# Moving the second row tile's down-projection from the next block's attention phase into the FFN loop, beside the first tile

A Trainium2 kernel in raw Bass, reviewed for correctness before it was run.

## The reference

~~~python
import numpy as np
import jax
import jax.numpy as jnp
def _softmax(x, axis=-1):
    return jax.nn.softmax(x, axis=axis)
def _gelu(x):
    return jax.nn.gelu(x, approximate=True)
def _silu(x):
    return jax.nn.silu(x)
def _sigmoid(x):
    return jax.nn.sigmoid(x)
def _layernorm(x, axis=-1, eps=1e-05):
    m = jnp.mean(x, axis=axis, keepdims=True)
    v = jnp.var(x, axis=axis, keepdims=True)
    return (x - m) / jnp.sqrt(v + eps)
def _scatter_add(tgt, idx, src, axis=0):
    return tgt.at[idx].add(src)
def _segment_sum(src, seg, n):
    return jax.ops.segment_sum(src, seg, n)
kernel_name = 'mk_xattn_ffn_d1_seqx_r2_1772a6'
def setup_inputs(seed: int=0):
    np.random.seed(seed)
    _w = jnp.asarray
    def _rec_inputs():
        import jax
        import jax.numpy as jnp
        _rk = jax.random.key(seed)
        x = -0.0002928 + 1 * jax.random.normal(jax.random.fold_in(_rk, 1), (4, 2048, 512), jnp.float32)
        _lenS = 2048 - jax.random.randint(jax.random.fold_in(_rk, 7), (4,), 0, max(1, 2048 // 4) + 1, jnp.int32)
        _lenS2 = 154 - jax.random.randint(jax.random.fold_in(_rk, 8), (4,), 0, max(1, 154 // 4) + 1, jnp.int32)
        _ctx_1024P = jax.random.normal(jax.random.fold_in(_rk, 11), (4, 16, 512), jnp.float32)
        _ctx_1024c = jax.random.dirichlet(jax.random.fold_in(_rk, 511), 0.3 * jnp.ones((16,), jnp.float32), (4, 154))
        _ctx_1024t = jnp.einsum('bsk,bkd->bsd', _ctx_1024c, _ctx_1024P)
        _ctx_1024t = _ctx_1024t * jax.lax.rsqrt(jnp.mean(jnp.square(_ctx_1024t)) + 1e-12) * 0.953939
        ctx_1024 = -1.39393e-06 + 0.999914 * (_ctx_1024t + 0.3 * jax.random.normal(jax.random.fold_in(_rk, 611), (4, 154, 512), jnp.float32))
        return (x, ctx_1024)
    x, ctx_1024 = _rec_inputs()
    def _L0_xattn_setup():
        import jax, jax.numpy as jnp
        import numpy as np
        import math
        B, T, D = (2, 1024, 512)
        H = 16
        KV = 8
        NREP = H // KV
        DH = D // H
        DEPTH = 12
        LAMBDA_INIT = 0.8 - 0.6 * math.exp(-0.3 * DEPTH)
        EPS = 1e-05
        key = jax.random.key(seed)
        ks = jax.random.split(key, 9)
        s = 0.02
        return {'q': jax.random.normal(ks[0], (B, T, D), jnp.float32), 'k': jax.random.normal(ks[1], (B, T, D), jnp.float32), 'v': jax.random.normal(ks[2], (B, T, D), jnp.float32), 'Wq': jax.random.normal(ks[3], (2 * H * DH, D), jnp.float32) * s, 'Wk': jax.random.normal(ks[4], (2 * KV * DH, D), jnp.float32) * s, 'Wv': jax.random.normal(ks[5], (KV * DH, D), jnp.float32) * s, 'Wo': jax.random.normal(ks[6], (D, D), jnp.float32) * s, 'lam': jnp.asarray(LAMBDA_INIT, jnp.float32), 'g': jnp.ones((D,), jnp.float32)}
    _L0_xattn_all = _L0_xattn_setup()
    _L0_xattn_in = {k: v for k, v in _L0_xattn_all.items() if k in ('Wq', 'Wk', 'Wv', 'Wo', 'lam', 'g')}
    del _L0_xattn_all
    def _L0_ffn_setup():
        import jax, jax.numpy as jnp
        import numpy as np
        LN_EPS = 1e-05
        def layer_norm(x, g, b):
            mu = jnp.mean(x, axis=-1, keepdims=True)
            var = jnp.mean(jnp.square(x - mu), axis=-1, keepdims=True)
            return (x - mu) * jax.lax.rsqrt(var + LN_EPS) * g + b
        def ternary_quant(w):
            scale = 1.0 / jnp.clip(jnp.mean(jnp.abs(w)), 1e-05)
            wq = jnp.clip(jnp.round(w * scale), -1.0, 1.0) / scale
            return w + jax.lax.stop_gradient(wq - w)
        key = jax.random.key(seed)
        ks = jax.random.split(key, 3)
        dim, hidden = (512, 2048)
        B, S = (8, 512)
        x = jax.random.normal(ks[0], (B, S, dim), dtype=jnp.float32)
        w1 = jax.random.normal(ks[1], (hidden, dim), dtype=jnp.float32) * 0.02
        w2 = jax.random.normal(ks[2], (dim, hidden), dtype=jnp.float32) * 0.02
        return {'x': x, 'ln1_g': jnp.ones((dim,), jnp.float32), 'ln1_b': jnp.zeros((dim,), jnp.float32), 'w1': w1, 'b1': jnp.zeros((hidden,), jnp.float32), 'ln2_g': jnp.ones((hidden,), jnp.float32), 'ln2_b': jnp.zeros((hidden,), jnp.float32), 'w2': w2, 'b2': jnp.zeros((dim,), jnp.float32)}
    _L0_ffn_all = _L0_ffn_setup()
    _L0_ffn_in = {k: v for k, v in _L0_ffn_all.items() if k in ('ln1_g', 'ln1_b', 'w1', 'b1', 'ln2_g', 'ln2_b', 'w2', 'b2')}
    del _L0_ffn_all
    return {'x': x, 'ctx_1024': ctx_1024, 'L0_xattn_Wq': _L0_xattn_in['Wq'], 'L0_xattn_Wk': _L0_xattn_in['Wk'], 'L0_xattn_Wv': _L0_xattn_in['Wv'], 'L0_xattn_Wo': _L0_xattn_in['Wo'], 'L0_xattn_lam': _L0_xattn_in['lam'], 'L0_xattn_g': _L0_xattn_in['g'], 'L0_ffn_ln1_g': _L0_ffn_in['ln1_g'], 'L0_ffn_ln1_b': _L0_ffn_in['ln1_b'], 'L0_ffn_w1': _L0_ffn_in['w1'], 'L0_ffn_b1': _L0_ffn_in['b1'], 'L0_ffn_ln2_g': _L0_ffn_in['ln2_g'], 'L0_ffn_ln2_b': _L0_ffn_in['ln2_b'], 'L0_ffn_w2': _L0_ffn_in['w2'], 'L0_ffn_b2': _L0_ffn_in['b2']}
def reference(x, ctx_1024, L0_xattn_Wq, L0_xattn_Wk, L0_xattn_Wv, L0_xattn_Wo, L0_xattn_lam, L0_xattn_g, L0_ffn_ln1_g, L0_ffn_ln1_b, L0_ffn_w1, L0_ffn_b1, L0_ffn_ln2_g, L0_ffn_ln2_b, L0_ffn_w2, L0_ffn_b2):
    import jax
    import jax.numpy as jnp
    def _L0_xattn_ref(q, k, v, Wq, Wk, Wv, Wo, lam, g):
        import jax, jax.numpy as jnp
        import numpy as np
        import math
        B, T, D = (2, 1024, 512)
        H = 16
        KV = 8
        NREP = H // KV
        DH = D // H
        DEPTH = 12
        LAMBDA_INIT = 0.8 - 0.6 * math.exp(-0.3 * DEPTH)
        EPS = 1e-05
        bsz, tgt_len, _ = q.shape
        src_len = k.shape[1]
        qp = q @ Wq.T
        kp = k @ Wk.T
        vp = v @ Wv.T
        q1, q2 = jnp.split(qp, 2, axis=-1)
        k1, k2 = jnp.split(kp, 2, axis=-1)
        q1 = q1.reshape(bsz, tgt_len, H, DH).transpose(0, 2, 1, 3)
        q2 = q2.reshape(bsz, tgt_len, H, DH).transpose(0, 2, 1, 3)
        k1 = k1.reshape(bsz, src_len, KV, DH).transpose(0, 2, 1, 3)
        k2 = k2.reshape(bsz, src_len, KV, DH).transpose(0, 2, 1, 3)
        vh = vp.reshape(bsz, src_len, KV, DH).transpose(0, 2, 1, 3)
        k1 = jnp.repeat(k1, NREP, axis=1)
        k2 = jnp.repeat(k2, NREP, axis=1)
        vh = jnp.repeat(vh, NREP, axis=1)
        scaling = 1.0
        s1 = jnp.einsum('bhtd,bhsd->bhts', q1, k1) * scaling
        s2 = jnp.einsum('bhtd,bhsd->bhts', q2, k2) * scaling
        w1 = jax.nn.softmax(s1.astype(jnp.float32), axis=-1).astype(q.dtype)
        w2 = jax.nn.softmax(s2.astype(jnp.float32), axis=-1).astype(q.dtype)
        w = w1 - lam * w2
        attn = jnp.einsum('bhts,bhsd->bhtd', w, vh)
        attn = attn.transpose(0, 2, 1, 3).reshape(bsz, tgt_len, D)
        rms = jax.lax.rsqrt(jnp.mean(attn * attn, axis=-1, keepdims=True) + EPS)
        attn = attn * rms * g
        attn = attn * (1.0 - LAMBDA_INIT)
        return attn @ Wo.T
    def _L0_ffn_ref(x, ln1_g, ln1_b, w1, b1, ln2_g, ln2_b, w2, b2):
        import jax, jax.numpy as jnp
        import numpy as np
        LN_EPS = 1e-05
        def layer_norm(x, g, b):
            mu = jnp.mean(x, axis=-1, keepdims=True)
            var = jnp.mean(jnp.square(x - mu), axis=-1, keepdims=True)
            return (x - mu) * jax.lax.rsqrt(var + LN_EPS) * g + b
        def ternary_quant(w):
            scale = 1.0 / jnp.clip(jnp.mean(jnp.abs(w)), 1e-05)
            wq = jnp.clip(jnp.round(w * scale), -1.0, 1.0) / scale
            return w + jax.lax.stop_gradient(wq - w)
        h = layer_norm(x, ln1_g, ln1_b)
        h = jnp.einsum('bsd,hd->bsh', h, ternary_quant(w1)) + b1
        h = jax.nn.gelu(h, approximate=False)
        h = layer_norm(h, ln2_g, ln2_b)
        out = jnp.einsum('bsh,dh->bsd', h, ternary_quant(w2)) + b2
        return out
    x = x + _L0_xattn_ref(_layernorm(x, axis=-1), ctx_1024, ctx_1024, L0_xattn_Wq, L0_xattn_Wk, L0_xattn_Wv, L0_xattn_Wo, L0_xattn_lam, L0_xattn_g)
    x = x + _L0_ffn_ref(_layernorm(x, axis=-1), L0_ffn_ln1_g, L0_ffn_ln1_b, L0_ffn_w1, L0_ffn_b1, L0_ffn_ln2_g, L0_ffn_ln2_b, L0_ffn_w2, L0_ffn_b2)
    return x
_drawn_inputs = setup_inputs
def setup_inputs(seed=0):
    import zlib
    import numpy as np
    out = dict(_drawn_inputs(seed))
    spreads = {'L0_xattn_g': (1.0, 0.6),
     'L0_ffn_ln1_g': (1.0, 0.2),
     'L0_ffn_ln1_b': (0.0, 0.1),
     'L0_ffn_b1': (0.0, 0.1),
     'L0_ffn_ln2_g': (1.0, 0.2),
     'L0_ffn_ln2_b': (0.0, 0.1),
     'L0_ffn_b2': (0.0, 0.1)}
    factors = {}
    for name, (base, spread) in spreads.items():
        noise = np.random.default_rng([zlib.crc32(name.encode()), seed]).standard_normal(out[name].shape)
        drawn = base * np.exp(spread * noise) if base else spread * noise
        out[name] = jnp.asarray(drawn.astype(out[name].dtype))
    for name, factor in factors.items():
        out[name] = (out[name] * factor).astype(out[name].dtype)
    return out
~~~

## The kernel before

This version passed the check below.

Parts that the change does not touch are left out, as marked.

~~~python
import math
from contextlib import ExitStack
import concourse.bass as bass
from concourse import mybir
F32 = mybir.dt.float32
F16 = mybir.dt.float16
ALU = mybir.AluOpType
ACT = mybir.ActivationFunctionType
AX = mybir.AxisListType
P = 128
D = 512
KD = D // P
BATCH, T, S = 4, 2048, 154
H, KV, DH = 16, 8, 32
HID = 2048
JH = HID // P
TB = 512
TT = TB // P
NBLK = BATCH * T // TB
BLK_PER_BATCH = T // TB
UNITS = 2 * H
KUNITS = 2 * KV
QM = UNITS * DH // P
UPT = P // DH
SR = S - P
SPAD = P + DH
STK = 3 * DH
STKM = STK + 3
MSCALE = 64.0
WSCALE = 256.0
LOG_PSCALE = math.log(1024.0)
VSCALE = 16.0
VC = DH + 1
EPS = 1e-5
LAMBDA_INIT = 0.8 - 0.6 * math.exp(-0.3 * 12)
UPB = 3
TBLK = -(-UNITS // UPB)
NT = TT * TBLK
ORDER = [m for p in range(QM // 2) for m in (p, p + QM // 2)]
ATTEND = [(w[0], int(w[1:] or 0)) for w in (
    "c e1 k14 k15 e2 g y0 y1 s0 l0 q0 s1 l1 q1 s2 v0 l2 h1 s3 v1 l3 h2 t0 y2 z0 z1 s4 v2 l4 q2 z2 s5 v3 l5 q3 t1 s6 v4 l6 h3 "
    "s7 v5 l7 h4 v6 t2 y3 z3 v7").split()]
LATE = {("e", 1): (1, 0, 8), ("e", 2): (1, 8, JH),
        ("h", 1): (2, 0, 8), ("h", 2): (2, 8, JH), ("h", 3): (3, 0, 8), ("h", 4): (3, 8, JH)}
QATT, QEARLY = 4, 7
FLAG = 3
NG = 3
def tokens(text):
    return [(w[0], int(w[1:])) for w in text.split()]
PE_PROLOGUE = tokens("x0 q0 q1 q2 a0 q3 m0 q4 m1 q5 t0 t1 m2 q6 t2 m3 q7 t3 m4 t4 t5 m5 t6 t7 m6 t8 t9 m7 t10 t11 m8 t12 t13 "
                     "m9 t14 t15 m10 n0")
DVE_PROLOGUE = tokens("x0 a0 t0 t1 t2 t3 m0 t4 t5 m1 t6 t7 m2 t8 m3 t9 t10 m4 t11 m5 t12 t13 m6 t14 t15 m7 m8 m9 m10 n0 n1")
ACT_PROLOGUE = tokens("x0 q0 q1 a0 q2 s0 q3 q4 q5 t0 t1 q6 t2 q7 t3 t4 t5 t6 t7 t8 t9 t10 t11 t12 t13 t14 t15")
POOL_PROLOGUE = tokens("q0 q1 p0 q2 q3 p1 q4 q5 p2 q6 q7 p3")
FIRST = tokens("r1 w0 b0 s0 l0 w1 s1 x1 l1 w2 q0 s2 v0 l2 w3 w4 s3 v1 l3 w5 t0 q1 s4 v2 l4 w6 s5 v3 l5 w7 w8 t1 q2 u12 u13 s6 v4 l6 "
               "w9 u14 u15 s7 v5 l7 q3 v6 t2 v7")
SIGNED_IN_FIRST = 10
ROUNDED_AHEAD, SIGNS_AHEAD = 3, 2
ROUNDER = 1.5 * 2.0 ** 23
W1_ORDER = (6,) + tuple(n for n in range(16) if n != 6)
W1_CUTS, W2_PIECES = (0, 4, 8, 10, 14, 16), 4
W_PIECES = len(W1_CUTS) - 1 + W2_PIECES
LOADS_AT = {14: (0,), 15: (1,), 16: (2, 3), 17: (4, 5), 18: (6,), 19: (7,), 20: (8,)}
SUMS_BY_ACT, SUMS_BY_DVE = {17: 0, 19: 2, 20: 4, 22: 5, JH * 2: 7}, {JH * 2: 1, JH * 2 + 1: 3, JH * 2 + 2: 6, JH * 2 + 3: 8}
VECTORS_AT = (1, 2, 3, 5, 6, 7, 8)
MAXIMA_AT = (4, 4, 4, 2, 4, 2, 4, 2, 4, 2, 4, 2, 4, 2, 0, 0)
TLAST = JH - 3
PAIR = 2 * UPT
QDMA = 3 * UPT * 16
def key_unit(slot):
    u = UPT * ORDER[slot // UPT] + slot % UPT
    return u // H * KV + (u % H) // (H // KV)
def maxima_beside(j):
    first = sum(MAXIMA_AT[:j])
    return list(range(first, first + MAXIMA_AT[j]))
def wait(eng, sem, c, per, k):
    if isinstance(c, int) and c * per + k <= 0:
        return
    eng.wait_ge(sem, c * per + k)
def wait_rows(eng, by_engines, by_dma, c):
    if c < 2:
        wait(eng, by_engines, c, TT, TT)
    else:
        wait(eng, by_dma, c - 2, 16 * TT, 16 * TT)
def build(nc, x, ctx, wq, wk, wv, wo, lam, g, ln1_g, ln1_b, w1, b1, ln2_g, ln2_b, w2, b2, out):
    x_blk = x.rearrange("b t d -> (b t) d").rearrange("(c s p) d -> c p s d", s=TT, p=P)
    out_blk = out.rearrange("b t d -> (b t) d").rearrange("(c s p) d -> c p s d", s=TT, p=P)
    k_store = nc.dram_tensor("k_store", (STKM, KUNITS, BATCH, SPAD), F16, kind="Internal").ap()
    v_store = nc.dram_tensor("v_store", (BATCH, P, 2 * (KV * DH + QM // 2 * P)), F16, kind="Internal").ap()
    VM = KV * DH
    with ExitStack() as es:
        def sb(name, shape, dt):
            return es.enter_context(nc.sbuf_tensor(name, shape, dt))
        def sem(name):
            return es.enter_context(nc.semaphore(name))
        ps = es.enter_context(nc.psum_tensor("ps", [P, 8, 512], F32))
        B_SREST, B_Q, B_O, B_L = 4, 5, 6, 7
        def row_bank(c, tb):
            return (B_O, B_L, 0, 1)[tb % row_banks(c)]
        def row_banks(c):
            return 4 if c else 2
        def ffn_bank(tt):
            return (2, 3, B_Q, B_Q)[tt]
        def upper_banks(c, gi):
            return slice(2, 5) if gi or c == 0 else slice(5, 8)
        def query_bank(c, n):
            if c == 0:
                return TT - 1 if n % 2 else B_Q
            if c == 1 and n == 0:
                return B_Q
            return (B_L, B_Q, B_Q, B_Q, B_L, 0, 1, 0)[n]
        B_H = 4
        wqT_hi, wqT_lo = sb("wqT_hi", [P, KD, 2 * H * DH], F16), sb("wqT_lo", [P, KD, 2 * H * DH], F16)
        woT_hi, woT_lo = sb("woT_hi", [P, KD, D], F16), sb("woT_lo", [P, KD, D], F16)
        w1T, w2T = sb("w1T", [P, KD, HID], F16), sb("w2T", [P, JH, D], F16)
        ident, ident16 = sb("ident", [P, P], F32), sb("ident16", [P, P], F16)
        rounder = sb("rounder", [P, 1], F32)
        ones = sb("ones", [P, P], F32)
        neghalf = sb("neghalf", [P, TT], F32)
        neglam = sb("neglam", [P, 1], F32)
        vec_src = [(b1, JH), (ln2_g, JH), (ln2_b, JH), (g, KD), (ln1_g, KD), (ln1_b, KD)]
        NV = sum(n for _, n in vec_src)
        vec_cols = sb("vec_cols", [P, NV], F32)
        vec_at = [sum(n for _, n in vec_src[:i]) for i in range(len(vec_src))]
        bias1, g2_col, b2ln_col, g_col, g1_col, b1ln_col = (
            vec_cols[:, at:at + n] for at, (_, n) in zip(vec_at, vec_src))
        wabs, wmean = sb("wabs", [P, 2, len(W1_CUTS) - 1], F32), sb("wmean", [P, 2], F32)
        wtotal = sb("wtotal", [P, 2], F32)
        wscale, wstep = sb("wscale", [P, 2], F32), sb("wstep", [P, 2], F32)
        b1ln16 = sb("b1ln16", [P, KD, 2], F16)
        g2_row, out_const = sb("g2_row", [P, D], F32), sb("out_const", [P, D], F32)
        k_att = sb("k_att", [P, KUNITS, SPAD], F16)
        MR = QM // 2 * UPT
        v_att = sb("v_att", [P, KV * (VC + DH) + MR * (VC + DH)], F16)
        v_main = v_att[:, 0:KV * VC].rearrange("p (h c) -> p h c", c=VC)
        v_main_lo = v_att[:, KV * VC:KV * (VC + DH)].rearrange("p (h c) -> p h c", c=DH)
        v_rest = v_att[:, KV * (VC + DH):KV * (VC + DH) + MR * VC].rearrange("p (m i c) -> p m i c", i=UPT, c=VC)
        v_rest_lo = v_att[:, KV * (VC + DH) + MR * VC:].rearrange("p (m i c) -> p m i c", i=UPT, c=DH)
        stack_raw = sb("stack_raw", [P, UNITS * TB // 2], F32)
        stack = stack_raw[:].bitcast(F16).rearrange("p (u t) -> p u t", u=UNITS)
        ctxT = stack_raw[:, 0:KD * BATCH * S].rearrange("p (k b s) -> p k b s", k=KD, b=BATCH)
        o1 = KD * BATCH * S
        wkT = stack_raw[:, o1:o1 + KD * D].rearrange("p (k n) -> p k n", k=KD)
        wvT = stack_raw[:, o1 + KD * D:o1 + KD * (D + VM)].rearrange("p (k n) -> p k n", k=KD)
        o2 = o1 + KD * (D + VM)
        NSTG = 5
        stage = stack_raw[:, o2:o2 + NSTG * D].rearrange("p (n d) -> p n d", n=NSTG)
        ARENA = 2 * 5 * TB + 3 * TT * D + JH * TB - TT * D
        arena = sb("arena", [P, ARENA], F32)
        cut = [0]
        def part(words):
            cut[0] += words
            assert cut[0] <= ARENA
            return arena[:, cut[0] - words:cut[0]]
        probs_raw = part(2 * 5 * TB)
        probs = probs_raw.rearrange("p (b n t) -> p b n t", b=2, n=5)
        x_in = probs_raw[:, 0:TT * D].rearrange("p (s d) -> p s d", s=TT)
        negmax = probs_raw[:, 6 * TB:6 * TB + TT * UNITS].rearrange("p (t u) -> p t u", t=TT)
        negmax16 = probs_raw[:, 6 * TB + TT * UNITS:6 * TB + TT * (UNITS + P // 2)].bitcast(F16).rearrange(
            "p (t e u) -> p t e u", t=TT, u=UNITS)
        def x_split(tt):
            at = 4 * TB + tt * D if tt < 2 else 8 * TB + (tt - 2) * D
            return probs_raw[:, at:at + D].bitcast(F16).rearrange("p (e d) -> p e d", e=2)
        xrows16 = part(KD * TB).bitcast(F16).rearrange("p (e k t) -> p e k t", e=2, k=KD)
        x_res_raw = part(TT * D)
        x_res = x_res_raw.rearrange("p (s d) -> p s d", s=TT)
        gg_raw = part(JH * TB)
        gg16 = gg_raw.bitcast(F16).rearrange("p (j e t) -> p j e t", j=JH, e=2)
        q32 = sb("q32", [P, 2, TB], F32)
        p16 = sb("p16", [P, 2, 5, TB], F16)
        p16_raw = p16[:].rearrange("p a b t -> p (a b t)").bitcast(F32)
        ln2_rows, pick = p16_raw[0:4, 2 * P:2 * P + D], p16_raw[0:4, 0:2 * P].rearrange("p (e n) -> p e n", e=2)
        rows16 = sb("rows16", [P, 2, KD, TB], F16)
        x_in0 = rows16[:].rearrange("p e k t -> p (e k t)").bitcast(F32).rearrange("p (s d) -> p s d", s=TT)
        attn16 = rows16[:].rearrange("p e k t -> p (e k t)").rearrange("p (k e t) -> p k e t", k=KD, e=2)
        q16 = sb("q16", [P, 2, 2, 2, TB], F16)
        q_pair = [q16[:, 0], q16[:, 1]]
        attn_raw = sb("attn_raw", [P, 9 * TB], F32)
        o_norm = [attn_raw[:, n * TB:(n + 1) * TB] for n in range(2)]
        attn = o_norm[1].rearrange("p (t d) -> p t d", t=TT)
        attn_nat = attn_raw[:, 2 * TB:3 * TB].bitcast(F16).rearrange("p (e t) -> p e t", e=2)
        p_split = [p16[:], attn_raw[:, 3 * TB:8 * TB].bitcast(F16).rearrange("p (e n t) -> p e n t", e=2, n=5)]
        cut16 = 8 * TB + 4 * JH
        attn_stats = attn_raw[:, cut16:cut16 + TT * KD * 6].rearrange("p (t m s) -> p t m s", t=TT, m=KD)
        cut16 += TT * KD * 6
        l_inv = attn_raw[:, cut16:cut16 + 2 * TT * UPT].rearrange("p (e b u) -> p e b u", e=2, b=2)
        cut16 += 2 * TT * UPT
        attn_mv = attn_raw[:, cut16:cut16 + 2 * TT].rearrange("p (t s) -> p t s", t=TT)
        attn_meansq = attn_raw[:, cut16 + 2 * TT:cut16 + 3 * TT]
        xhat = attn_raw[:, 0:TT * D].rearrange("p (s d) -> p s d", s=TT)
        gelu_t = attn_raw[:, 0:NG * TB].rearrange("p (b t) -> p b t", b=NG)
        gsq_t = attn_raw[:, NG * TB:2 * NG * TB].rearrange("p (b t) -> p b t", b=NG)
        acc = attn_raw[:, 2 * NG * TB:(2 * NG + 2) * TB].rearrange("p (e t) -> p e t", e=2)
        row_words = sb("row_words", [P, TB // 2], F32)
        negmaxT = row_words[0:2 * UNITS, 0:TB // 2].bitcast(F16)
        signs = attn_raw[:, 0:8 * TB].bitcast(F16).rearrange("p (n t) -> p n t", n=16)
        sign_first = g2_row[:].bitcast(F16).rearrange("p (n t) -> p n t", n=2)
        k16 = attn_raw[:, 0:KV * BATCH * SPAD // 2].bitcast(F16).rearrange(
            "p (m e b s) -> p m e b s", m=KUNITS // UPT, e=2, b=BATCH)
        vec_rows = row_words[0:NV, 0:P]
        v_new = [attn_raw[:, at:at + 3 * TB // 2] for at in (6 * TB, 15 * TB // 2, 0, 3 * TB // 2)]
        v_first, v_second = attn_raw[:, 6 * TB:], attn_raw[:, 0:3 * TB]
        bias_sums = attn_raw[:, 8 * TB:8 * TB + 4 * JH].rearrange("p (e j) -> p e j", e=2)
        krows, kshift = k_att[0:2], k_att[0:3]
        stack_ones = p16[0:UNITS, 1, 4, :]
        ln2_16 = sb("ln2_16", [P, 2, 2, JH], F16)
        stats = sb("stats", [P, 2, TT, 6], F32)
        gate = sb("gate", [P, 1], F32)
        table = sb("table", [P, 2], F32)
# ... lines 210 to 257 left out
        s_ht, s_ht_hi, s_ht_lo = sem("h_transposed"), sem("h_hi"), sem("h_lo")
        s_f1, s_gelu, s_gsq, s_gg_hi, s_gg_lo, s_acc = (sem(n) for n in (
            "hidden", "gelu", "gelu_square", "gelu_hi", "gelu_lo", "gelu_summed"))
        s_f2, s_sums, s_gln, s_rstd4, s_const = (sem(n) for n in (
# ... lines 262 to 269 left out
        N_KV_TILES = 2 * BATCH + D // P + VM // P
        KGRP = [(m, pair) for m in range(KUNITS * DH // P) for pair in range(BATCH // 2)]
        NTERN = 2 * JH
        NVEC = len(vec_src) + 2
        T_KEYS, T_VALUES = 2 * BATCH + D // P, N_KV_TILES + 2
        TERN_BANK = (0, 1, 2, 4)
        def x_bank(c, tt):
            return (B_Q, B_O, B_L, B_Q)[tt] if c else tt
        VEC_AT = N_KV_TILES - 3
# ... lines 279 to 332 left out
        def _(sp):
# ... lines 334 to 415 left out
            def iteration(i):
                ahead, ahead2 = i < NBLK - 1, i < NBLK - 2
                keys_next = ahead and (i + 1) % BLK_PER_BATCH == 0
                if i == 0:
                    for p, (n0, n1) in enumerate(((0, 6), (6, 9), (9, 10))):
# ... lines 421 to 426 left out
                else:
                    for what, n in ATTEND:
                        if what == "z":
                            store(i - 1, n)
                            if n:
                                load_x_res(i, n - 1)
                        elif what == "q" and n % 2 and ahead:
                            stack_queries(i + 1, n // 2, i)
                        elif what == "t":
# ... lines 436 to 444 left out
                if keys_next:
                    load_keys((i + 1) // BLK_PER_BATCH)
                    load_values((i + 1) // BLK_PER_BATCH)
                if ahead:
                    for p in range(QATT // 2 if i else 1, QM // 2):
                        stack_queries(i + 1, p, i)
# ... lines 451 to 472 left out
        def _(pool):
# ... lines 474 to 533 left out
            def iteration(i):
                ahead, ahead2 = i < NBLK - 1, i < NBLK - 2
                for what, n in ATTEND if i else FIRST:
                    if what == "r":
# ... lines 538 to 540 left out
                    elif what == "z" and i:
                        add_constant(i - 1, n)
                    elif what == "q" and ahead:
                        q_lo(i + 1, n)
                power(1, s_var2, s_rstd2, i)
# ... lines 546 to 548 left out
                power_half(i, 1)
                if ahead:
                    q_lo(i + 1, QATT)
                wait(pool, s_xhat2, i, TT, TT)
                if ahead:
                    for n in range(QATT + 1, QM):
                        q_lo(i + 1, n)
# ... lines 556 to 574 left out
        def _(act):
# ... lines 576 to 663 left out
            def gelu(c, j):
# ... lines 665 to 667 left out
                if j >= NG:
                    wait(act, s_acc, c, JH - 1, max(1, j - NG))
                    wait(act, s_gg_lo, c, JH, j - NG + 1)
                act.activation(gelu_t[:, j % NG, :], ps[:, B_H + j % 2, :], ACT.Gelu, bias=bias1[:, j:j + 1],
                               scale=wstep[:, 0:1]).then_inc(s_gelu, 1)
# ... lines 673 to 706 left out
            def iteration(i):
                ahead, ahead2 = i < NBLK - 1, i < NBLK - 2
                for what, n in ATTEND if i else FIRST:
                    if what == "s":
# ... lines 711 to 715 left out
                    elif what == "x":
                        x_hi(n)
                    elif what == "q" and ahead:
                        q_hi(i + 1, n)
                attn_hi(i, KD - 1)
# ... lines 721 to 724 left out
                if ahead2:
                    ln1_rows(i + 2, range(TT))
                    x_rows_hi(i + 2, range(TT))
                if ahead:
                    for n in range(QATT, QEARLY):
                        q_hi(i + 1, n)
                h_hi(i)
                if ahead:
                    for n in range(QEARLY, QM):
                        q_hi(i + 1, n)
# ... lines 735 to 738 left out
            for what, n in ACT_PROLOGUE:
                if what == "s":
                    for ahead in range(SIGNS_AHEAD):
                        ternary_sign(ahead)
                elif what == "t":
                    ternary_copy(n)
# ... lines 745 to 753 left out
        def _(dve):
# ... lines 755 to 1029 left out
            def gelu_lo(c, j):
                wait(dve, s_gg_hi, c, JH, j + 1)
                dve.scalar_tensor_tensor(gg16[:, j, 1, :], gelu_t[:, j % NG, :], g2_col[:, j:j + 1],
                                         gg16[:, j, 0, :], ALU.mult, ALU.subtract).then_inc(s_gg_lo, 1)
            def gelu_norm(c):
                G = 4
# ... lines 1036 to 1063 left out
            def iteration(i):
                ahead, ahead2 = i < NBLK - 1, i < NBLK - 2
                if i == 0:
                    for n in range(ROUNDED_AHEAD):
# ... lines 1068 to 1096 left out
                for j in range(JH):
                    beside = maxima_beside(j) if ahead else []
                    row_maxima(i + 1, beside[:2])
                    gelu_lo(i, j)
                    if i == 0:
                        output_vectors(j)
                    row_maxima(i + 1, beside[2:])
                    if ahead and j == TLAST:
                        split_maxima(i + 1)
                if ahead:
                    copy_maxima(i + 1)
            setup()
# ... lines 1109 to 1129 left out
        def _(pe):
# ... lines 1131 to 1199 left out
                ins.then_inc(s_bias, 1)
            def output_vectors(j):
                if j == VECTORS_AT[1]:
                    pe.wait_ge(s_l2, 2)
                    for n in range(JH):
                        ins = pe.matmul(ps[0:4, 3, :], ln2_16[:, :, :, n].rearrange("p e h -> p (e h)"), w2T[:, n, :],
                                        start=(n == 0), stop=(n == JH - 1))
                    ins.then_inc(s_lnrow, 1)
                elif j in (VECTORS_AT[3], VECTORS_AT[5]):
                    e = int(j == VECTORS_AT[5])
                    if e:
                        pe.wait_ge(s_rows, 1)
                    else:
                        pe.wait_ge(s_lncopy, 1)
                        pe.wait_ge(s_pick, 3)
                    pe.matmul(ps[:, 3, :], pick[:, e, :], ln2_rows, start=True, stop=True).then_inc(s_spread, 1)
            def split_product(dst, w_hi, w_lo, r_hi, r_lo, first, last):
                pe.matmul(dst, w_hi, r_hi, start=first, stop=False)
                pe.matmul(dst, w_hi, r_lo, start=False, stop=False)
                return pe.matmul(dst, w_lo, r_hi, start=False, stop=last)
            def x_transposes(c, tts=range(TT)):
                for tt in tts:
                    wait(pe, s_xt_lo, c, TT, 1 if c and tt == 3 else 0)
                    wait(pe, s_xhat1, c, TT, tt + 1)
                    rows = (x_in if c >= 2 else x_in0)[:, tt, :]
                    for k in range(KD):
                        ins = pe.transpose(ps[:, x_bank(c, tt), k * P:(k + 1) * P], rows[:, k * P:(k + 1) * P], ident[:])
                    ins.then_inc(s_xt, 1)
            def queries(c, n):
                m = ORDER[n]
                wait_rows(pe, s_xt_lo, s_xd, c)
                if c == 0:
                    if n >= 2:
                        wait(pe, s_q32, c, QM, n - 1)
                elif n < 2 and c >= 2:
                    wait(pe, s_p, c - 1, 2 * QM, 2)
                elif n == 1:
                    wait(pe, s_q32, c, QM, n)
                elif 2 <= n < 4:
                    wait(pe, s_q32, c, QM, n)
                    if n == 2 and c >= 2:
                        wait(pe, s_y, c - 2, TT, 3)
                elif n == 4:
                    wait(pe, s_norm, c - 1, QM, QM)
                elif 5 <= n < 7:
                    wait(pe, s_mid, c - 1, TT, n - 4)
                elif n == 7:
                    wait(pe, s_q32, c, QM, 6)
                for k in range(KD):
                    cols = slice(m * P, (m + 1) * P)
                    ins = split_product(ps[:, query_bank(c, n), :], wqT_hi[:, k, cols], wqT_lo[:, k, cols], xrows16[:, 0, k, :],
                                        xrows16[:, 1, k, :], k == 0, k == KD - 1)
                ins.then_inc(s_q, 1)
            def row_scores(c, tb):
                b, tt = divmod(tb, TT)
                u0, u1 = UPB * b, min(UPB * b + UPB, UNITS)
                if tb == 0:
                    pe.wait_ge(s_katt, 16 * (c // BLK_PER_BATCH + 1))
                p = (u1 - 1) // PAIR
                if tt == 0 and (b == 0 or p > (u0 - 1) // PAIR):
                    wait_stacked(pe, c, p % 2, p // 2 + 1)
                if tb >= row_banks(c):
                    wait(pe, s_tmax, c, NT, tb - row_banks(c) + (2 - tb % 2 if c else 1))
                elif tb == 2:
                    wait(pe, s_q32, c, QM, QM)
                for w, u in enumerate(range(u0, u1)):
                    ins = pe.matmul(ps[:, row_bank(c, tb), w * S:(w + 1) * S], stack[0:STK, u, tt * P:(tt + 1) * P],
                                    k_att[0:STK, key_unit(u), 0:S], start=True, stop=True)
                ins.then_inc(s_t, 1)
            def transpose_maxima(c):
                wait(pe, s_nmlo, c, 1, 1)
                for tt in range(TT):
                    ins = pe.transpose(ps[:, B_O, 0:TB // 2].bitcast(F16)[:, tt * P:(tt + 1) * P],
                                       negmax16[:, tt, :, :].rearrange("p e u -> p (e u)"), ident16[:])
                ins.then_inc(s_nmt, 1)
            def scores(c, gi):
                if gi == 0:
                    wait(pe, s_nmst, c, 32, 32)
                    if c == 0:
                        pe.wait_ge(s_ternC, JH)
                        pe.wait_ge(s_sone_row, 16)
                    if c:
                        wait(pe, s_gelu, c - 1, JH, JH)
                    if 0 < c < NBLK - 1:
                        wait_rows(pe, s_xt_lo, s_xd, c + 1)
                elif gi == 1 and c:
                    wait(pe, s_p, c, 2 * QM, 1)
                    wait(pe, s_gln, c - 1, 1, 1)
                    wait(pe, s_y, c - 1, TT, 2)
                else:
                    wait(pe, s_p, c, 2 * QM, 2 * gi)
                upper = upper_banks(c, gi).start
                for i in range(UPT):
                    u = UPT * gi + i
                    ins = pe.matmul(ps[:, i if i < 2 else upper + i - 2, :], k_att[0:STKM, key_unit(u), 0:P], stack[0:STKM, u, :], start=True, stop=True)
                    if i == 1:
                        ins.then_inc(s_s, 1)
                for i in range(UPT):
                    u = UPT * gi + i
                    ins = pe.matmul(ps[DH * i:DH * i + DH, upper + 2, :], k_att[0:STKM, key_unit(u), P:SPAD],
                                    stack[0:STKM, u, :], start=True, stop=True)
                ins.then_inc(s_s, 1)
            def values(c, gi):
                mp, split = ORDER[gi] % (QM // 2), p_split[gi % 2]
                wait(pe, s_p_lo, c, QM, gi + 1)
                wait(pe, s_norm, c, QM, gi)
                if gi == 0:
                    pe.wait_ge(s_vatt, 64 * (c // BLK_PER_BATCH + 1))
                    if c == 0:
                        wait(pe, s_xt_lo, 1, TT, TT)
                    elif c < NBLK - 1:
                        wait(pe, s_q32, c + 1, QM, 1)
                for tt in range(TT):
                    cols = slice(tt * P, (tt + 1) * P)
                    o = ps[:, B_O + tt // 2, tt % 2 * UPT * VC:(tt % 2 + 1) * UPT * VC].rearrange("p (i c) -> p i c", c=VC)
                    pe.matmul(o, split[:, 0, 4, cols], v_rest[:, mp, :, :], start=(tt % 2 == 0), stop=False)
                    pe.matmul(o, split[:, 1, 4, cols], v_rest[:, mp, :, :], start=False, stop=False)
                    pe.matmul(o[:, :, 0:DH], split[:, 0, 4, cols], v_rest_lo[:, mp, :, :], start=False, stop=False)
                    for i in range(UPT):
                        kv = (UPT * mp + i) // (H // KV)
                        pe.matmul(o[:, i, :], split[:, 0, i, cols], v_main[:, kv, :], start=False, stop=False)
                        pe.matmul(o[:, i, :], split[:, 1, i, cols], v_main[:, kv, :], start=False, stop=False)
                        ins = pe.matmul(o[:, i, 0:DH], split[:, 0, i, cols], v_main_lo[:, kv, :], start=False,
                                        stop=(tt % 2 == 1 and i == UPT - 1))
                ins.then_inc(s_pv, 1)
            def out_projection(c, tt, pairs):
                wait(pe, s_attT, c, 16 * KD, 16 * (pairs[-1] + 1))
                cols = slice(tt * P, (tt + 1) * P)
                for k in pairs:
                    ins = split_product(ps[:, tt, :], attn16[:, k, 0, cols], attn16[:, k, 1, cols], woT_hi[:, k, :],
                                        woT_lo[:, k, :], k == 0, k == KD - 1)
                if pairs[-1] == KD - 1:
                    ins.then_inc(s_wo, 1)
            def h_transposes(c):
                if c == 0:
                    pe.wait_ge(s_w2, 16 * JH)
                if c < NBLK - 1:
                    wait(pe, s_q32, c + 1, QM, 5)
                else:
                    wait(pe, s_y, c - 1, TT, TT)
                for tt in range(TT):
                    wait(pe, s_xhat2, c, TT, tt + 1)
                    for k in range(KD):
                        ins = pe.transpose(ps[:, B_H + k, tt * P:(tt + 1) * P], xhat[:, tt, k * P:(k + 1) * P], ident[:])
                ins.then_inc(s_ht, 1)
            def hidden(c, j):
                if j >= 2:
                    wait(pe, s_gelu, c, JH, j - 1)
                for k in range(KD):
                    if j == 0:
                        wait(pe, s_ht_lo, c, KD, k + 1 if k else 2)
                    for e in range(2):
                        ins = pe.matmul(ps[:, B_H + j % 2, :], w1T[:, k, j * P:(j + 1) * P], rows16[:, e, k, :],
                                        start=(k == 0 and e == 0), stop=(k == KD - 1 and e == 1))
                ins.then_inc(s_f1, 1)
            def ffn_late(c, tt, js):
                for j in js:
                    if j == 0 and tt == 2:
                        wait(pe, s_p, c + 1, 2 * QM, 2)
                        if c + 2 < NBLK:
                            wait(pe, s_q32, c + 2, QM, 2)
                    elif j == 0 and tt == 3:
                        wait(pe, s_y, c, TT, tt)
                        if c + 2 < NBLK:
                            wait(pe, s_q32, c + 2, QM, 4)
                    elif tt == 1:
                        wait(pe, s_gg_lo, c, JH, j + 1)
                    for e in range(2):
                        ins = pe.matmul(ps[:, ffn_bank(tt), :], gg16[:, j, e, tt * P:(tt + 1) * P], w2T[:, j, :],
                                        start=(j == 0 and e == 0), stop=(j == JH - 1 and e == 1))
                if js[-1] == JH - 1:
                    ins.then_inc(s_f2, 1)
            def ffn_step(c, j, banks):
                wait(pe, s_gg_lo, c, JH, j + 1)
                for tt, bank in enumerate(banks):
                    for e in range(2):
                        ins = pe.matmul(ps[:, bank, :], gg16[:, j, e, tt * P:(tt + 1) * P], w2T[:, j, :],
                                        start=(j == 0 and e == 0), stop=(j == JH - 1 and e == 1))
                    if j == JH - 1:
                        ins.then_inc(s_f2, 1)
            def gelu_sums(c):
                wait(pe, s_acc, c, JH - 1, JH - 1)
                wait(pe, s_gelu, c, JH, JH - 1)
                for e in range(2):
                    for tt in range(TT):
                        ins = pe.matmul(ps[:, B_H, e * TT + tt:e * TT + tt + 1], acc[:, e, tt * P:(tt + 1) * P],
                                        ones[:, 0:1], start=True, stop=True)
                ins.then_inc(s_sums, 1)
            def iteration(i):
                ahead, ahead2 = i < NBLK - 1, i < NBLK - 2
                for what, n in ATTEND if i else FIRST:
                    if what == "s":
                        scores(i, n)
                    elif what == "b":
                        bias_vector()
                    elif what == "x":
                        pe.wait_ge(s_bias, 2)
                        x_transposes(n)
                    elif what == "v":
                        if n == QM - 1:
                            wait(pe, s_p, i, 2 * QM, 2 * QM)
                            for tt in range(TT):
                                out_projection(i, tt, (0,))
                        values(i, n)
                    elif (what, n) in LATE and i:
                        tt, j0, j1 = LATE[what, n]
                        ffn_late(i - 1, tt, range(j0, j1))
                    elif what == "c" and i:
                        transpose_maxima(i)
                    elif what == "k" and i:
                        ffn_step(i - 1, n, (2,))
                    elif what == "g" and i:
                        gelu_sums(i - 1)
                    elif what == "q" and ahead:
                        queries(i + 1, n)
                for pairs in ((1, 2), (3,)):
                    for tt in range(TT):
                        out_projection(i, tt, pairs)
                if ahead:
                    for n in range(QATT, QEARLY):
                        queries(i + 1, n)
                h_transposes(i)
                if ahead:
                    for n in range(QEARLY, QM):
                        queries(i + 1, n)
                banks = (2,) if ahead else range(TT)
                for j in range(JH):
                    beside = maxima_beside(j) if ahead else []
                    hidden(i, j)
                    if i == 0:
                        output_vectors(j)
                    for tb in beside[:2]:
                        row_scores(i + 1, tb)
                    if j >= FLAG:
                        ffn_step(i, j - FLAG, banks)
                    for tb in beside[2:]:
                        row_scores(i + 1, tb)
                for j in range(JH - FLAG, JH - 2 if ahead else JH):
                    if j == JH - 1:
                        gelu_sums(i)
                    ffn_step(i, j, banks)
            setup()
            for what, n in PE_PROLOGUE:
                if what == "t":
                    ternary(n)
                elif what == "x":
                    x_transposes(n)
                elif what == "q":
                    queries(0, n)
                elif what == "a":
                    weight_totals()
                elif what == "b":
                    bias_vector()
                elif what == "m":
                    for tt in range(TT):
                        row_scores(0, n * TT + tt)
                elif what == "n":
                    transpose_maxima(0)
            for i in range(NBLK):
                iteration(i)
    return nc
_INS = ["x", "ctx_1024", "L0_xattn_Wq", "L0_xattn_Wk", "L0_xattn_Wv", "L0_xattn_Wo", "L0_xattn_lam", "L0_xattn_g",
        "L0_ffn_ln1_g", "L0_ffn_ln1_b", "L0_ffn_w1", "L0_ffn_b1", "L0_ffn_ln2_g", "L0_ffn_ln2_b", "L0_ffn_w2",
        "L0_ffn_b2"]
def kernel(**inputs):
    import numpy as np
    import concourse.bacc as bacc
    from concourse.bass_utils import run_bass_kernel_spmd
    nc = bacc.Bacc("TRN2", target_bir_lowering=False, num_devices=1, dynamic_dma_scratch_size=4096)
    arrays, args = {}, []
    for name in _INS:
        a = np.ascontiguousarray(inputs[name])
        if a.ndim == 0:
            a = a.reshape(1)
        arrays[f"in_{name}"] = a
        args.append(nc.dram_tensor(f"in_{name}", a.shape, mybir.dt.from_np(a.dtype), kind="ExternalInput").ap())
    out = nc.dram_tensor("out", (BATCH, T, D), F32, kind="ExternalOutput").ap()
    build(nc, *args, out)
    return run_bass_kernel_spmd(nc, [arrays], core_ids=[0]).results[0]["out"]
~~~

## The change

In every block but the last, the second FFN matmul for row tile 1 used to run late, in the next block's attention phase, through the `e1` and `e2` tokens. The change accumulates tile 1 together with tile 0 inside the hidden-layer loop, using banks 2 and 3 in `ffn_step`, and finishes both with `k14` and `k15`. This fills TensorE while it waits for GELU results and shortens the critical start of the next block's attention phase. Tiles 2 and 3 stay late.

~~~diff
--- before.py
+++ after.py
@@ -37,12 +37,11 @@
 TBLK = -(-UNITS // UPB)
 NT = TT * TBLK
 ORDER = [m for p in range(QM // 2) for m in (p, p + QM // 2)]
 ATTEND = [(w[0], int(w[1:] or 0)) for w in (
-    "c e1 k14 k15 e2 g y0 y1 s0 l0 q0 s1 l1 q1 s2 v0 l2 h1 s3 v1 l3 h2 t0 y2 z0 z1 s4 v2 l4 q2 z2 s5 v3 l5 q3 t1 s6 v4 l6 h3 "
+    "c k14 k15 g y0 y1 s0 l0 q0 s1 l1 q1 s2 v0 l2 h1 s3 v1 l3 h2 t0 y2 z0 z1 s4 v2 l4 q2 z2 s5 v3 l5 q3 t1 s6 v4 l6 h3 "
     "s7 v5 l7 h4 v6 t2 y3 z3 v7").split()]
-LATE = {("e", 1): (1, 0, 8), ("e", 2): (1, 8, JH),
-        ("h", 1): (2, 0, 8), ("h", 2): (2, 8, JH), ("h", 3): (3, 0, 8), ("h", 4): (3, 8, JH)}
+LATE = {("h", 1): (2, 0, 8), ("h", 2): (2, 8, JH), ("h", 3): (3, 0, 8), ("h", 4): (3, 8, JH)}
 QATT, QEARLY = 4, 7
 FLAG = 3
 NG = 3
 def tokens(text):
@@ -1361,10 +1360,8 @@
                     elif j == 0 and tt == 3:
                         wait(pe, s_y, c, TT, tt)
                         if c + 2 < NBLK:
                             wait(pe, s_q32, c + 2, QM, 4)
-                    elif tt == 1:
-                        wait(pe, s_gg_lo, c, JH, j + 1)
                     for e in range(2):
                         ins = pe.matmul(ps[:, ffn_bank(tt), :], gg16[:, j, e, tt * P:(tt + 1) * P], w2T[:, j, :],
                                         start=(j == 0 and e == 0), stop=(j == JH - 1 and e == 1))
                 if js[-1] == JH - 1:
@@ -1406,9 +1403,9 @@
                         ffn_late(i - 1, tt, range(j0, j1))
                     elif what == "c" and i:
                         transpose_maxima(i)
                     elif what == "k" and i:
-                        ffn_step(i - 1, n, (2,))
+                        ffn_step(i - 1, n, (2, 3))
                     elif what == "g" and i:
                         gelu_sums(i - 1)
                     elif what == "q" and ahead:
                         queries(i + 1, n)
@@ -1421,9 +1418,9 @@
                 h_transposes(i)
                 if ahead:
                     for n in range(QEARLY, QM):
                         queries(i + 1, n)
-                banks = (2,) if ahead else range(TT)
+                banks = (2, 3) if ahead else range(TT)
                 for j in range(JH):
                     beside = maxima_beside(j) if ahead else []
                     hidden(i, j)
                     if i == 0:
~~~

## The check

The check is the build for the chip, then a run in the instruction-level simulator with its race detector on. The run must end, and the outputs must be finite and agree with the reference within bounds. The ways it can end:

A. it passes
B. a data race: two accesses to the same memory (SBUF, PSUM or DRAM) that nothing orders, a PSUM bank conflict among them
C. a semaphore race: a wait that different increments can meet, or an increment or clear that is not ordered with a wait and can change what the wait sees
D. deadlock or hang: instructions wait on each other for ever, whether the build finds the cycle, the simulator stops, or the run times out
E. NaN or inf turns up in an output or on the way
F. wrong values: finite, but they differ from the reference by more than the check allows
G. a read of memory that was never written or still holds another tile's data, or an access out of bounds
H. the build refuses the kernel: no space, an operand or instruction that the hardware rules do not allow, or a check of the builder such as low-precision accumulation
I. the chip stops the program with an error

## The review, before the run

**What moves.** In every block but the last, bank 3 now holds an open accumulation group. It runs from `ffn_step(i, 0, (2, 3))`, issued at loop step j = 3, until `k15` in the next block. Before, bank 3 was first written by the FFN at `e1`, after the whole hidden loop. Every other user of bank 3 inside that longer window has to be checked.

**Bank 3 users beside the FFN.**
- `out_projection` with tt = 3 writes bank 3. Its reader feeds the residual, then `xhat`, then `h_transposes` and `hidden`. `ffn_step` needs GELU results that descend from these, so the two are ordered.
- `row_scores(i + 1, …)` uses `(B_O, B_L, 0, 1)` for c ≥ 1, `hidden` uses 4 and 5, and later-block queries use 7, 5, 0 and 1. None touches bank 3.
- `scores` with gi = 1 takes banks 2 to 4 and waits `s_y` for two tiles of the previous block. Safe.
- `query_bank(0, n)` uses `TT - 1` = 3, but only in the prologue.
- `output_vectors(j)` runs in the same loop when i == 0. It writes `ps[0:4, 3, :]` at j = 2 and `ps[:, 3, :]` at j = 5 and j = 7. This collides.

**Block 0, step by step.** `VECTORS_AT` is (1, 2, 3, 5, 6, 7, 8). TensorE takes entries 1, 3 and 5, that is j = 2, 5 and 7. The Vector side also calls `output_vectors(j)`, after `gelu_lo(i, j)`. Its body is not shown, but the alternation and the semaphores `s_lnrow`, `s_lncopy`, `s_spread` and `s_rows` put its evacuations at j = 3, 6 and 8.

At j = 2 TensorE fills `ps[0:4, 3, :]` and raises `s_lnrow`. At j = 3 it issues `hidden(0, 3)`, row scores 12 and 13, and then `ffn_step(0, 0, (2, 3))`, which writes all of bank 3 with `start=True`.

The waits before that write are:
- `s_gelu` ≥ 2;
- `s_tmax` ≥ 10, which DVE meets at its j = 2;
- `s_gg_lo` ≥ 1.

None says that the row in bank 3 has been copied. `pe.wait_ge(s_lncopy, 1)` stands only at j = 5. The Vector copy follows `gelu_lo(0, 3)`, which itself needs `hidden(0, 3)`. The read and the overwrite are therefore unordered, and TensorE is likely to arrive first.

At j = 5 the `pick` matmul writes bank 3 with `start=True, stop=True`, which destroys the tile-1 partial sums of hidden chunks 0 and 1. `ffn_step(0, 2, …)` then adds onto the spread row. At j = 6 the Vector read of that row is unordered with `ffn_step(0, 3, …)`. The same happens at j = 7 and 8.

Even with lucky timing, the values for tile 1 of block 0 and the spread rows would be wrong. The unordered accesses come first. The Trainium skill's PSUM page also says that two engines on one bank and quadrant at the same time collide.

**Counts.** `s_f2` still rises four times per block in tile order. `k15` now raises it for tiles 0 and 1, and `h2` and `h4` for tiles 2 and 3. The last block keeps `range(TT)`.

**Removed wait.** The `s_gg_lo` wait for tt == 1 in `ffn_late` is dead now, and `ffn_step` has the same wait. Safe.

**`gelu_sums` on bank 4.** It keeps its `s_acc` and `s_gelu` waits. Losing the `e` tokens removes no ordering it needs.

**Hang.** `s_lncopy` is still raised by Vector work that does not wait for the new matmuls to finish. No cycle found.

**Shapes and numerics.** Same operands, same slices and same accumulation order over j. Nothing new for the build to refuse.

**Least trust.** Bank 3 in the i == 0 hidden loop, between `output_vectors` and `ffn_step(i, j - FLAG, banks)`.

Chances: A 3%, B 84%, C 1%, D 1%, E 1%, F 7%, G 1%, H 1%, I 1%.

Forecast: B

## The result

The version failed with a data race.

~~~text
PsumBankConflict: PSUM bank conflict (core 0): DVE READ(ps) and the earlier PE WRITE(ps) both use PSUM bank 3, partitions 0-31, and nothing orders them: the earlier instruction is PE instruction #1404 and engine DVE is only synchronized with PE instructions through #1400. Two engines may not access one 2048-byte PSUM bank within the same 32-partition quadrant at the same time, reads included and whether or not their bytes overlap (here partitions 0-127 on PE and 0-3 on DVE): the bank is one single-ported RAM per partition and the hardware does not arbitrate. On trn2 the NEFF runs to completion and NRT reports TRAINIUM_NC_ERROR_TYPE_PSUM_COLLISION (NRT_EXEC_COMPLETED_WITH_ERR, code 1004), a colliding read can return corrupted data and a colliding Activation or DVE write is mostly dropped; measured for every pairing of a PE write, an Activation read or write and a DVE read or write in one block, clean across quadrants and across banks. Order the two with a semaphore wait, or put them on different banks. (neuron-cc's scheduler fences such pairs, in a pass concourse does not run; Tile serializes the accesses to each PSUM bank.)
Prior Instruction I-14785 :  PE Matmult out=[dt.float32@ps_set+1536:[[4096, 128], [1, 512]]] in=[dt.float16@w2T_set:[[8192, 128], [1, 512]], dt.float16@arena_set+19072:[[34816, 128], [1, 128]]] start_tensor_calc=False stop_tensor_calc=False tile_size=(128, 128) tile_position=(0, 0) 
Current Instruction I-8385 : DVE TensorCopy wait:S[ln2_product]>=1 out=[dt.float32@p16_set+256:[[2560, 4], [1, 512]]] in=[dt.float32@ps_set+1536:[[4096, 4], [1, 512]]]  update:S[ln2_copied]++1
~~~

## The repair

A later version passed the same check. Against the failing version:

~~~diff
--- before.py
+++ after.py
@@ -32,21 +32,22 @@
 VSCALE = 16.0
 VC = DH + 1
 EPS = 1e-5
 LAMBDA_INIT = 0.8 - 0.6 * math.exp(-0.3 * 12)
 UPB = 3
 TBLK = -(-UNITS // UPB)
 NT = TT * TBLK
 ORDER = [m for p in range(QM // 2) for m in (p, p + QM // 2)]
 ATTEND = [(w[0], int(w[1:] or 0)) for w in (
-    "c k14 k15 g y0 y1 s0 l0 q0 s1 l1 q1 s2 v0 l2 h1 s3 v1 l3 h2 t0 y2 z0 z1 s4 v2 l4 q2 z2 s5 v3 l5 q3 t1 s6 v4 l6 h3 "
+    "c e1 k14 k15 g y0 y1 s0 l0 e2 q0 s1 l1 q1 s2 v0 l2 h1 s3 v1 l3 h2 t0 y2 z0 z1 s4 v2 l4 q2 z2 s5 v3 l5 q3 t1 s6 v4 l6 h3 "
     "s7 v5 l7 h4 v6 t2 y3 z3 v7").split()]
-LATE = {("h", 1): (2, 0, 8), ("h", 2): (2, 8, JH), ("h", 3): (3, 0, 8), ("h", 4): (3, 8, JH)}
+LATE = {("e", 1): (1, 0, 8), ("e", 2): (1, 8, JH),
+        ("h", 1): (2, 0, 8), ("h", 2): (2, 8, JH), ("h", 3): (3, 0, 8), ("h", 4): (3, 8, JH)}
 QATT, QEARLY = 4, 7
 FLAG = 3
 NG = 3
 def tokens(text):
     return [(w[0], int(w[1:])) for w in text.split()]
 PE_PROLOGUE = tokens("x0 q0 q1 q2 a0 q3 m0 q4 m1 q5 t0 t1 m2 q6 t2 m3 q7 t3 m4 t4 t5 m5 t6 t7 m6 t8 t9 m7 t10 t11 m8 t12 t13 "
                      "m9 t14 t15 m10 n0")
 DVE_PROLOGUE = tokens("x0 a0 t0 t1 t2 t3 m0 t4 t5 m1 t6 t7 m2 t8 m3 t9 t10 m4 t11 m5 t12 t13 m6 t14 t15 m7 m8 m9 m10 n0 n1")
 ACT_PROLOGUE = tokens("x0 q0 q1 a0 q2 s0 q3 q4 q5 t0 t1 q6 t2 q7 t3 t4 t5 t6 t7 t8 t9 t10 t11 t12 t13 t14 t15")
@@ -94,18 +95,20 @@
             return es.enter_context(nc.semaphore(name))
         ps = es.enter_context(nc.psum_tensor("ps", [P, 8, 512], F32))
         B_SREST, B_Q, B_O, B_L = 4, 5, 6, 7
         def row_bank(c, tb):
             return (B_O, B_L, 0, 1)[tb % row_banks(c)]
         def row_banks(c):
             return 4 if c else 2
         def ffn_bank(tt):
             return (2, 3, B_Q, B_Q)[tt]
+        def loop_banks(c):
+            return (2, 3) if c else (2,)
         def upper_banks(c, gi):
             return slice(2, 5) if gi or c == 0 else slice(5, 8)
         def query_bank(c, n):
             if c == 0:
                 return TT - 1 if n % 2 else B_Q
             if c == 1 and n == 0:
                 return B_Q
             return (B_L, B_Q, B_Q, B_Q, B_L, 0, 1, 0)[n]
         B_H = 4
@@ -1355,18 +1358,20 @@
                 for j in js:
                     if j == 0 and tt == 2:
                         wait(pe, s_p, c + 1, 2 * QM, 2)
                         if c + 2 < NBLK:
                             wait(pe, s_q32, c + 2, QM, 2)
                     elif j == 0 and tt == 3:
                         wait(pe, s_y, c, TT, tt)
                         if c + 2 < NBLK:
                             wait(pe, s_q32, c + 2, QM, 4)
+                    elif tt == 1:
+                        wait(pe, s_gg_lo, c, JH, j + 1)
                     for e in range(2):
                         ins = pe.matmul(ps[:, ffn_bank(tt), :], gg16[:, j, e, tt * P:(tt + 1) * P], w2T[:, j, :],
                                         start=(j == 0 and e == 0), stop=(j == JH - 1 and e == 1))
                 if js[-1] == JH - 1:
                     ins.then_inc(s_f2, 1)
             def ffn_step(c, j, banks):
                 wait(pe, s_gg_lo, c, JH, j + 1)
                 for tt, bank in enumerate(banks):
                     for e in range(2):
@@ -1392,40 +1397,40 @@
                     elif what == "x":
                         pe.wait_ge(s_bias, 2)
                         x_transposes(n)
                     elif what == "v":
                         if n == QM - 1:
                             wait(pe, s_p, i, 2 * QM, 2 * QM)
                             for tt in range(TT):
                                 out_projection(i, tt, (0,))
                         values(i, n)
-                    elif (what, n) in LATE and i:
+                    elif (what, n) in LATE and i and (what == "h" or i == 1):
                         tt, j0, j1 = LATE[what, n]
                         ffn_late(i - 1, tt, range(j0, j1))
                     elif what == "c" and i:
                         transpose_maxima(i)
                     elif what == "k" and i:
-                        ffn_step(i - 1, n, (2, 3))
+                        ffn_step(i - 1, n, loop_banks(i - 1))
                     elif what == "g" and i:
                         gelu_sums(i - 1)
                     elif what == "q" and ahead:
                         queries(i + 1, n)
                 for pairs in ((1, 2), (3,)):
                     for tt in range(TT):
                         out_projection(i, tt, pairs)
                 if ahead:
                     for n in range(QATT, QEARLY):
                         queries(i + 1, n)
                 h_transposes(i)
                 if ahead:
                     for n in range(QEARLY, QM):
                         queries(i + 1, n)
-                banks = (2, 3) if ahead else range(TT)
+                banks = loop_banks(i) if ahead else range(TT)
                 for j in range(JH):
                     beside = maxima_beside(j) if ahead else []
                     hidden(i, j)
                     if i == 0:
                         output_vectors(j)
                     for tb in beside[:2]:
                         row_scores(i + 1, tb)
                     if j >= FLAG:
                         ffn_step(i, j - FLAG, banks)
~~~

## Which parts matter

Each of these was run through the same check:

- the repair without its part at lines 1364 to 1364 (from `for e in range(2):`) of the failing version: passed the check
- the repair without its part at lines 41 to 43 (from `"c k14 k15 g y0 y1 s0 l0 q0 s1 l1 q1 s2 v0 l2 h1 s3 v1 l3 h2 t0 y2 z0 `) of the failing version: deadlocked ("DeadlockException: Deadlock detected! / simulate(): machine quiescent with 34 timeline(s) still parked — deadlock: /   core 0 I-15105: parked on DeviceAcquire { device: Engine { engine: PE, component: WAIT_STAGE }, role: OTHER, parts: DeviceParts { mask: 65535, mode: 0 } }")
- only the part of the repair at lines 41 to 43 (from `"c k14 k15 g y0 y1 s0 l0 q0 s1 l1 q1 s2 v0 l2 h1 s3 v1 l3 h2 t0 y2 z0 `) of the failing version: failed with a data race, as before
- only the part of the repair at lines 103 to 103 (from `def upper_banks(c, gi):`) of the failing version: failed with a data race, as before
- only the part of the repair at lines 1364 to 1364 (from `for e in range(2):`) of the failing version: failed with a data race, as before
- only the part of the repair at lines 1401 to 1401 (from `elif (what, n) in LATE and i:`) of the failing version: failed with a data race, as before

## Why

**The fault.** The change sets `banks = (2, 3) if ahead else range(TT)`. As a result, `ffn_step(i, j - FLAG, banks)` opens a bank 3 accumulation inside the hidden loop of every block but the last. In block 0 the same loop also runs `output_vectors(j)`, which owns bank 3.

With `VECTORS_AT = (1, 2, 3, 5, 6, 7, 8)`, PE writes `ps[0:4, 3, :]` at j = 2 and raises `s_lnrow`. The Vector engine copies that row out later. In the code shown, PE checks that copy only with `pe.wait_ge(s_lncopy, 1)` at j = 5, but `ffn_step(0, 0, (2, 3))` is issued at j = 3.

**The message, decoded.** The earlier instruction reads `w2T_set` at offset 0, so it is hidden chunk 0. `gg_raw` begins 9216 words into the arena, which is 18432 half-words. 19072 − 18432 = 640 = 512 + 128, so `e` = 1 and `tt` = 1. Its output offset is 1536 = 3 × 512, which is bank 3. It is the last of the four matmuls of `ffn_step(0, 0, (2, 3))`.

If matmuls are numbered consecutively, #1401 to #1404 are that step. #1400 is then the last matmul of `row_scores(1, 13)`, since `maxima_beside(3)` is [12, 13]. The Vector engine issues `row_maxima(i + 1, beside[:2])`, `gelu_lo(i, j)` and `output_vectors(j)` in that order. "Only synchronized … through #1400" fits a copy at its j = 3, although that copy's body is left out.

The current instruction waits on `ln2_product`, writes `p16_set+256` (`ln2_rows`) and raises `ln2_copied`. It is therefore the evacuation of the row. Nothing makes PE wait for it before #1404.

The version before the change was ordered. There `e1` wrote bank 3 only after `ffn_step(0, 13, …)` had waited for fourteen `s_gg_lo` increments. The Vector engine issues `gelu_lo(0, 13)` after its `output_vectors(8)`, and 8 is the last step in `VECTORS_AT`.

**The repair.** `loop_banks(c)` returns `(2,)` for block 0 and `(2, 3)` afterwards. Its use in `banks = loop_banks(i) if ahead else range(TT)` takes the FFN off bank 3 while `output_vectors` runs. Later blocks have no `output_vectors`, because it stands under `if i == 0`, so they keep the intended move. This removes the conflict itself and does not merely quiet the checker.

The rest puts block 0's tile 1 back into the next block's attention phase, with `e2` now after `l0` instead of after `k15`. The `e1` and `e2` tokens and `LATE` entries bring back `ffn_late(0, 1, …)`. The test `what == "h" or i == 1` keeps it to that block. The `k` line uses the same bank list.

**What the runs decide.**
- The parts at 41–43, 103, 1364 and 1401, each alone, leave the race as before. The definition at 103 alone has no caller.
- Without 41–43 the kernel deadlocks. Block 0's tile 1 is then computed nowhere, so that block raises `s_f2` three times instead of four. In PE order `k15` raises it once, then `s1` waits on `s_y` for two tiles, and only after that does `h2` raise `s_f2` again. If the second `s_y` needs the second `s_f2` (its body is left out), PE waits in front of its own increment. The message names only a parked PE device, so the exact waiter is not settled.
- Without 1364 the kernel passes. PE has already waited for `s_gg_lo` in `ffn_step` through chunk 13 before `e1`, and through chunk 15 before `e2`. The restored wait is redundant.

The two lines that call `loop_banks` were not run separately. That the `banks` line cures the race follows from the code, and the other parts failing alone agree with it. Dropping the `i == 1` test, and the need for `e2`'s new place after `l0`, were not run. The later bank 3 clashes at j = 5 to 8 were also never reached by a run.

## On a chip

It would do harm on a chip. The Trainium skill's PSUM page says that a TensorE write and a VectorE read on one bank and quadrant at the same time raise an error and can return wrong data. By the code, even without an overlap in time, a late copy takes FFN sums for the LN2 row, and the `pick` matmuls with `start=True` overwrite tile 1's open accumulation.

## The review in hindsight

The review was right, and it named the very pair that the tool reported. The deciding step was to list every user of bank 3 over the longer life of the accumulation, and then to place `output_vectors` and `ffn_step` on one loop step: "None says that the row in bank 3 has been copied." It set the waits PE had actually passed at j = 3 against `pe.wait_ge(s_lncopy, 1)` at j = 5. It also inferred the place of the Vector copy from `VECTORS_AT` and the semaphore names, and the tool's instruction numbers fit that place.

One small flaw: it gave the row-score wait as "`s_tmax` ≥ 10". That is the count within the block; with `NT` = 44 the real value for c = 1 is 54. The conclusion does not depend on it.

## What to carry to other kernels

When an accumulation is started earlier, its PSUM bank is in use from an earlier point. List every other user of that bank over the new lifetime, including work that runs only in the first trip. A semaphore that protects the bank at a later loop step does not protect a write moved in front of it. When the move is undone for one trip only, check that the work of that trip still happens somewhere, since dropping it here turned the race into a deadlock.
